# A change to a kernel

A Trainium2 kernel in raw Bass. Each change is traced through the code before it is run; then its result is given, and at the end why.

## The inputs

From the reference program:

~~~python
kernel_name = 'mk_seq_postln_d1_jaxref_r4_73cf97'
~~~

The reference program's inputs, by name, type and shape:

~~~text
L0_attn_hidden_states: float32 [2, 1024, 512]
L0_attn_Wq: float32 [512, 2048]
L0_attn_Wk: float32 [512, 2048]
L0_attn_Wv: float32 [512, 2048]
L0_attn_Wo: float32 [2048, 512]
L0_ffn_w_router: float32 [512]
L0_ffn_wq: float32 [512, 2048]
L0_ffn_bq: float32 [2048]
L0_ffn_wk: float32 [512, 1024]
L0_ffn_bk: float32 [1024]
L0_ffn_wv: float32 [512, 1024]
L0_ffn_bv: float32 [1024]
L0_ffn_wo: float32 [2048, 512]
L0_ffn_w_gate: float32 [512, 2048]
L0_ffn_w_up: float32 [512, 2048]
L0_ffn_w_down: float32 [2048, 512]
L0_ffn_ln1_w: float32 [512]
L0_ffn_ln2_w: float32 [512]
~~~

## The kernel

This version passes the check below. Parts that the changes do not touch are left out, as marked.

~~~python
from contextlib import ExitStack
import numpy as np
import concourse.bass as bass
from concourse import mybir
F32 = mybir.dt.float32
F32R = mybir.dt.float32r
BF16 = mybir.dt.bfloat16
I32 = mybir.dt.int32
ALU = mybir.AluOpType
ACT = mybir.ActivationFunctionType
AX = mybir.AxisListType.X
P = 128
NB, T, D = 2, 1024, 512
KT = D // P
TT = T // P
HD = 128
NH = 16
BLK = 64
HG = 2
NG = NH // HG
GW = HG * HD
PIECE = KT * GW
SCALE = float(HD) ** -0.5
NEG = -1e30
LN_EPS, RMS_EPS = 1e-5, 1e-6
KSEL = T // 8
NKV = 8
FF = 2048
NSEL = NB * KSEL
SPLIT_SLOTS, RAW_SLOTS = 5, 3
O_SLOTS = 3
QKV_ORDER = (("q", 0), ("k", 0), ("v", 0), ("q", 1), ("q", 2), ("k", 1), ("v", 1), ("q", 3))
class Signal:
    def __init__(self, sem):
        self.sem, self.count = sem, 0
class Queue:
    def __init__(self):
        self.items, self.reached = [], {}
    def wait(self, *tokens):
        for token in tokens:
            if token is None:
                continue
            sig, value = token
            if self.reached.get(sig, 0) < value:
                self.reached[sig] = value
                self.items.append(("wait", sig.sem, value))
    def do(self, fn, signal=None, by=1):
        if signal is None:
            self.items.append(("run", fn, None, 0))
            return None
        signal.count += by
        self.items.append(("run", fn, signal.sem, by))
        return signal, signal.count
    def replay(self, eng):
        for item in self.items:
            if item[0] == "wait":
                eng.wait_ge(item[1], item[2])
            else:
                ins = item[1](eng)
                if item[2] is not None:
                    ins.then_inc(item[2], item[3])
def strided(ap, offset, step, count, width):
    return bass.AP(tensor=ap.tensor, offset=ap.offset + offset,
                   ap=[list(ap.ap[0]), [step, count], [1, width]])
def build(nc, x, Wq, Wk, Wv, Wo, w_router, wq, bq, wk, bk, wv, bv, wo, w_gate, w_up, w_down,
          ln1_w, ln2_w, rope, out):
    with ExitStack() as ctx:
        def sb(name, shape, dt=F32):
            return ctx.enter_context(nc.sbuf_tensor(name, shape, dt))
        def bank(name):
            return ctx.enter_context(nc.psum_tensor(name, [P, 512], F32))
        def signal(name):
            return Signal(ctx.enter_context(nc.semaphore(name)))
        y_dram = [nc.dram_tensor(f"y_dram{b}", [T, D], F32, kind="Internal").ap() for b in range(NB)]
        NHEADS = NB * NH
        XT_N, QK_N, V_N, PT_N, O_N = KT * T, T, TT * GW, TT * 3 * P, T
# ... lines 77 to 83 left out
        def carve(offset, *shape):
            n = int(np.prod(shape))
            view = arena[:, offset:offset + n]
            if len(shape) == 2:
                return view.rearrange("p (a b) -> p a b", a=shape[0])
            if len(shape) == 3:
                return view.rearrange("p (a b c) -> p a b c", a=shape[0], b=shape[1])
            return view
# ... lines 92 to 94 left out
        vv = [carve(start["v"] + i * V_N, TT, GW) for i in range(2)]
        pT = [carve(start["pT"] + i * PT_N, TT * 3 * P) for i in range(2)]
        oT = [[carve(start["oT"] + (2 * s + i) * O_N, T) for i in range(2)] for s in range(O_SLOTS)]
        wsp = [[carve(start["w"] + (2 * s + i) * PIECE, PIECE) for i in range(2)] for s in range(SPLIT_SLOTS)]
        yacc = sb("yacc", [P, TT, D])
        wraw = [sb(f"wraw{i}", [P, PIECE]) for i in range(RAW_SLOTS)]
        prob = [sb(f"prob{i}", [P, 3 * P]) for i in range(2)]
        work = [sb(f"work{i}", [P, D]) for i in range(6)]
        ident = sb("ident", [P, P])
        mask_l = sb("mask_l", [P, P], BF16)
        mask_r = sb("mask_r", [P, P], BF16)
        stat = sb("stat", [P, 64])
        router = sb("router", [P, D])
        proj = [bank("proj0"), bank("proj1")]
        sbank = [bank("s0"), bank("s1")]
        tbank = bank("tp")
        obank = [bank("o0"), bank("o1")]
        ybank = bank("y")
        pe, dve, act, pool, sp = Queue(), Queue(), Queue(), Queue(), Queue()
        const_ready = signal("const_ready")
        raw_loaded = [signal(f"raw_loaded{i}") for i in range(RAW_SLOTS)]
        w_hi_done, w_lo_done, w_lo_done_dve = signal("w_hi_done"), signal("w_lo_done"), signal("w_lo_done_dve")
        x_loaded = [signal(f"x_loaded{i}") for i in range(2)]
        x_turned, x_hi_done, x_lo_done = signal("x_turned"), signal("x_hi_done"), signal("x_lo_done")
        projected, proj_hi_done, proj_lo_done = (signal("projected"), signal("proj_hi_done"),
                                                 signal("proj_lo_done"))
        scored, max_done, negmax_done, exp_done, recip_done, norm_done = (
            signal("scored"), signal("max_done"), signal("negmax_done"), signal("exp_done"),
            signal("recip_done"), signal("norm_done"))
# ... lines 124 to 139 left out
        pe.wait(consts, t)
        def three_passes(out_ap, pairs, start, stop, tail_signal=None, skip=False):
            tok = None
            n = len(pairs)
            for i, (l, r) in enumerate(pairs):
                for j, (a, b) in enumerate(((0, 0), (0, 1), (1, 0))):
                    last = i == n - 1 and j == 2
                    tok = pe.do(lambda e, a=l[a], b=r[b], s=start and i == 0 and j == 0, f=stop and last:
                                e.matmul(out_ap, a, b, start=s, stop=f, skip_group_check=skip),
                                tail_signal if last else None)
            return tok
        def split_from_psum(src, hi, lo, ready, hi_sig, lo_sig, *free):
            act.wait(ready, *free)
            t_hi = act.do(lambda e: e.activation(hi, src, ACT.Copy), hi_sig)
            dve.wait(ready, t_hi, *free)
            t_lo = dve.do(lambda e: e.tensor_tensor(lo, src, hi.bitcast(F32), ALU.subtract), lo_sig)
            return t_hi, t_lo
        stream = []
        def columns(w, c):
            return w[:, c * GW:(c + 1) * GW].rearrange("(k p) n -> p k n", p=P)
        def rows(w, c):
            return w[c * GW:(c + 1) * GW, :].rearrange("(k p) n -> p k n", p=P)
        for b in range(NB):
            for g in range(NG):
                stream += [(("q", b, g), columns(Wq, g)), (("v", b, g), columns(Wv, g)),
                           (("k", b, g), columns(Wk, g))]
                G = b * NG + g
# ... lines 167 to 184 left out
        lo_queue = [lambda n: pool]
        def load_next():
            while issued[0] < len(stream) and free_slots and (issued[0] < RAW_SLOTS or issued[0] - RAW_SLOTS in raw_free):
                n = issued[0]
                slot_of[n], split_used[n] = free_slots.pop(0)
                _, src = stream[n]
                raw = wraw[n % RAW_SLOTS]
                sp.wait(*raw_free.get(n - RAW_SLOTS, ()))
                dst = raw[:].rearrange("p (k n) -> p k n", k=src.shape[1])
                loaded[n] = sp.do(lambda e, dst=dst, src=src: e.dma_start(dst, src), raw_loaded[n % RAW_SLOTS], 16)
                issued[0] += 1
        def split_next():
            n = issued[1]
            raw, (hi, lo) = wraw[n % RAW_SLOTS], wsp[slot_of[n]]
            act.wait(loaded[n], split_used[n])
            t_hi = act.do(lambda e: e.activation(hi, raw[:], ACT.Copy), w_hi_done)
            eng = lo_queue[0](n)
# ... lines 202 to 208 left out
        def split_loaded(upto):
            while issued[1] < min(upto, issued[0]):
                split_next()
        def piece(key):
            n = number[key]
            split_loaded(n + 1)
            pe.wait(*split_tokens[n])
            return wsp[slot_of[n]]
        def retire(key, token):
            free_slots.append((slot_of[number[key]], token))
            load_next()
        proj_free = [(), ()]
        proj_turn = [0]
        def take_proj(i=None):
            if i is None:
                i = proj_turn[0] % 2
                proj_turn[0] += 1
            pe.wait(*proj_free[i])
            return i
        work_free = [None] * 6
        xT_ready = {}
        xT_last_use = {}
        def load_x(b, t):
            slot = t % 2
            sp.wait(work_free[slot])
            return sp.do(lambda e: e.dma_start(work[slot][:], x[b, t * P:(t + 1) * P, :]), x_loaded[slot], 16)
        def turn_x(b, t, bank=1):
            slot = t % 2
            x_in = load_x(b, t)
            i = take_proj(bank)
            pe.wait(x_in)
            for k in range(KT):
                tok = pe.do(lambda e, k=k: e.transpose(proj[i][:, k * P:(k + 1) * P],
                                                       work[slot][:, k * P:(k + 1) * P], ident[:]),
                            x_turned if k == KT - 1 else None)
            work_free[slot] = tok
            src = proj[i][:, :].rearrange("p (k n) -> p k n", k=KT)
            cols = slice(t * P, (t + 1) * P)
            xT_ready[t] = split_from_psum(src, xT[0][:, :, cols], xT[1][:, :, cols], tok,
                                          x_hi_done, x_lo_done, xT_last_use.get(t))
            proj_free[i] = xT_ready[t]
        def load_resid(b, t, free=None):
            sp.wait(free)
            return sp.do(lambda e: e.dma_start(yacc[:, t, :], x[b, t * P:(t + 1) * P, :]), resid_loaded[t], 16)
        CH = 512
        q_ready, k_ready, v_ready = {}, {}, {}
        s_done = {}
        pv_done = {}
        def project_qk(H, which, c):
            b, h = divmod(H, NH)
            w = piece((which, b, h // HG))
            for t in range(c * 4, c * 4 + 4):
                pe.wait(*xT_ready[t])
            i = take_proj(0)
            hcols = slice((h % HG) * HD, (h % HG + 1) * HD)
            w4 = [half.rearrange("p (k n) -> p k n", k=KT) for half in w]
            cols = slice(c * CH, (c + 1) * CH)
            pairs = [([w4[0][:, k, hcols], w4[1][:, k, hcols]], [xT[0][:, k, cols], xT[1][:, k, cols]])
                     for k in range(KT)]
            three_passes(proj[i][:, :], pairs[:KT // 2], True, False)
            yield
            tok = three_passes(proj[i][:, :], pairs[KT // 2:], False, True, projected)
            for t in range(c * 4, c * 4 + 4):
                xT_last_use[t] = tok
            dst = qT if which == "q" else kT
            last_reader = s_done.get((H - 1, {("q", 0): 3, ("q", 1): 7, ("k", 0): 4, ("k", 1): 7}[which, c]))
            ready = split_from_psum(proj[i][:, :], dst[0][:, cols], dst[1][:, cols], tok,
                                    proj_hi_done, proj_lo_done, last_reader)
            proj_free[i] = ready
            (q_ready if which == "q" else k_ready)[H, c] = ready
            if h % HG == HG - 1 and c == 1:
                retire((which, b, h // HG), tok)
        def project_v(G, t):
            b, g = divmod(G, NG)
            w = piece(("v", b, g))
            pe.wait(*xT_ready[t])
            i = take_proj(1)
            w4 = [half.rearrange("p (k n) -> p k n", k=KT) for half in w]
            cols = slice(t * P, (t + 1) * P)
            tok = three_passes(proj[i][:, 0:GW], [([xT[0][:, k, cols], xT[1][:, k, cols]],
                                                   [w4[0][:, k, :], w4[1][:, k, :]]) for k in range(KT)],
                               True, True, projected)
            xT_last_use[t] = tok
            last_reader = pv_done.get((HG * G - 1, t))
            ready = split_from_psum(proj[i][:, 0:GW], vv[0][:, t, :], vv[1][:, t, :], tok,
                                    proj_hi_done, proj_lo_done, last_reader)
            proj_free[i] = ready
            v_ready[G, t] = ready
            if t == TT - 1:
                retire(("v", b, g), tok)
        def key_tiles(i):
            return list(range(max(i - 1, 0), min(i + 2, TT)))
        s_free = [None, None]
        prob_free = [None, None]
        normed = {}
# ... lines 304 to 326 left out
        def softmax(H, i):
# ... lines 328 to 335 left out
            t = dve.do(lambda e: e.tensor_scalar(nm, mx, -SCALE, None, ALU.mult), negmax_done)
            act.wait(t, prob_free[u % 2])
            t = act.do(lambda e: e.activation(pr[:, 0:n], sbank[s][:, 0:n], ACT.Exp, bias=nm, scale=SCALE,
                                              accum_out=sm), exp_done)
            s_free[s] = t
            normed[H, i] = (t, pr, sm, rc, n)
        def normalise(H, i):
            t, pr, sm, rc, n = normed[H, i]
            dve.wait(t)
            t = dve.do(lambda e: e.reciprocal(rc, sm), recip_done)
            dve.wait(t)
            normed[H, i] = dve.do(lambda e: e.tensor_scalar(pr[:, 0:n], pr[:, 0:n], rc, None, ALU.mult), norm_done)
        def turn_probs(H, i):
            u = H * TT + i
            pr = prob[u % 2]
            js = key_tiles(i)
            pe.wait(normed[H, i], *t_free[0])
            for m, j in enumerate(js):
                tok = pe.do(lambda e, m=m: e.transpose(tbank[:, m * P:(m + 1) * P], pr[:, m * P:(m + 1) * P],
                                                       ident[:]), turned if j == js[-1] else None)
            prob_free[u % 2] = tok
            n = len(js)
            src = tbank[:, 0:n * P].rearrange("p (m q) -> p m q", m=n)
            o = js[0] * 3 * P + (i - js[0] + 1) * P
            dst = [strided(pT[z], o, 2 * P, n, P) for z in range(2)]
            pt_ready[H, i] = split_from_psum(src, dst[0], dst[1], tok, pt_hi_done, pt_lo_done,
                                             *(pv_done.get((H - 1, j)) for j in js))
            t_free[0] = pt_ready[H, i]
# ... lines 364 to 366 left out
        def weigh_values(H, j):
            G, h = H // HG, H % NH
            pe.wait(*v_ready[G, j], *pt_ready[H, min(j + 1, TT - 1)])
            hc = slice((H % HG) * HD, (H % HG + 1) * HD)
            v_ = [vv[z][:, j, hc] for z in range(2)]
            tiles = key_tiles(j)
            for half in (0, 1):
                mine = [i for i in tiles if i // 4 == half]
                if not mine:
                    continue
                first = (half == 0 and j == 0) or (half == 1 and j == 3)
                if first:
                    pe.wait(*o_free[half])
                o = j * 3 * P + (mine[0] - j + 1) * P
                n = len(mine) * P
                c = (mine[0] % 4) * P
                last = (half == 0 and j == 4) or (half == 1 and j == TT - 1)
                tok = three_passes(obank[half][:, c:c + n],
                                   [(v_, [pT[z][:, o:o + n] for z in range(2)])], first, last,
                                   attended, skip=True)
                if last:
                    slot = H % O_SLOTS
                    cols = slice(half * CH, half * CH + CH)
                    o_ready[H, half] = split_from_psum(obank[half][:, :], oT[slot][0][:, cols],
                                                       oT[slot][1][:, cols], tok, o_hi_done, o_lo_done,
                                                       wo_done.get((H - O_SLOTS) // HG))
                    o_free[half] = o_ready[H, half]
            pv_done[H, j] = tok
        y_free = [None]
        y_sum = {}
        def project_out(G, t):
            b, g = divmod(G, NG)
            w = piece(("o", b, g))
            w2 = [half.rearrange("p (k n) -> p k n", k=HG) for half in w]
            for hl in range(HG):
                pe.wait(*o_ready[HG * G + hl, t // 4])
            pe.wait(y_free[0])
            cols = slice(t * P, (t + 1) * P)
            tok = three_passes(ybank[:, :], [([oT[(HG * G + hl) % O_SLOTS][z][:, cols] for z in range(2)],
                                              [w2[z][:, hl, :] for z in range(2)]) for hl in range(HG)],
                               True, True, y_made)
            dve.wait(tok, y_sum[b, t])
            y_sum[b, t] = y_free[0] = dve.do(
                lambda e: e.tensor_tensor(yacc[:, t, :], ybank[:, :], yacc[:, t, :], ALU.add), y_added)
            if t == TT - 1:
                wo_done[G] = tok
                retire(("o", b, g), tok)
        def scratch(name, n=1, dt=F32):
            return sb(name, [P, n], dt)
# ... lines 416 to 419 left out
        low = scratch("low", P, BF16)
        column = scratch("column", P, BF16)
# ... lines 422 to 427 left out
        rank, before = scratch("rank", TT), scratch("before", TT)
        chosen = scratch("chosen", TT, BF16)
        place = work[5][:].bitcast(BF16)
# ... lines 431 to 456 left out
        ln_step, rstd_step, layer2_step = signal("ln_step"), signal("rstd_step"), signal("layer2_step")
        act_step, pe_step = signal("act_step"), signal("pe_step")
        y_stored = [signal(f"y_stored{t}") for t in range(TT)]
        out_stored = [signal(f"out_stored{i}") for i in range(2)]
        def dve_then(fn, sig=None):
            t = dve.do(fn, sig or ln_step)
            dve.wait(t)
            return t
        def inverse_root(after, dst, buf, src, mult, eps):
            pool.wait(after, dve_small)
            t = pool.do(lambda e: e.tensor_scalar(buf, src, mult, eps, ALU.mult, ALU.add), rstd_step)
            pool.wait(t)
            return pool.do(lambda e: e.tensor_tensor(dst, buf, neg_half[:], ALU.pow), rstd_step)
        def moments(src, i):
            dve_then(lambda e: e.bn_stats(bn_out[i][:], src))
            return dve_then(lambda e: e.bn_aggr(mv[i][:], bn_out[i][:]))
        scored_tile = {}
        plain = []
        rstd_read = [None, None]
        def finish_layer1(b, t):
            i = t % 2
            row = yacc[:, t, :]
            dve.wait(y_sum[b, t])
            stats = moments(row, i)
            r = inverse_root(stats, rstd[i][:], tmp[i][:], mv[i][:, 1:2], 1.0, LN_EPS)
            yield
            dve.wait(r)
            normal = dve_then(lambda e: e.tensor_scalar(row, row, mv[i][:, 0:1], rstd[i][:], ALU.subtract, ALU.mult))
            sp.wait(normal)
            stored = sp.do(lambda e: e.dma_start(y_dram[b][t * P:(t + 1) * P, :], row), y_stored[t], 16)
            dve.wait(bcast)
            scored_tile[b, t] = dve.do(lambda e: e.tensor_tensor_reduce(
                products[:], row, router[:], 1.0, 0.0, ALU.mult, ALU.add, score[:, b * TT + t:b * TT + t + 1]), ln_step)
            if b + 1 == NB:
                plain.append(finish_plain(b, t, stored))
            else:
                yield from finish_plain(b, t, stored)
        def finish_plain(b, t, stored):
# ... lines 495 to 501 left out
            dve_then(lambda e: e.tensor_scalar(rstd[i][:], rstd[i][:], 2.0, None, ALU.mult))
            dve.wait(work_free[2 + i])
            t2 = dve.do(lambda e: e.tensor_scalar(work[2 + i][:], row, mv[i][:, 0:1], rstd[i][:], ALU.subtract,
                                                  ALU.mult), ln_step)
# ... lines 506 to 512 left out
        selected = {}
        bank1_free = [True]
        rope_read = []
        def choose(b):
# ... lines 517 to 520 left out
            def take(n):
                if tail:
                    pe.wait(*o_free[n % 2])
                    return obank[n % 2]
                return proj[take_proj(1)]
            def give(n, token):
                if tail:
                    o_free[n % 2] = (token,)
                else:
                    proj_free[1] = (token,)
            for half in range(2):
# ... lines 532 to 535 left out
                for a in range(4):
                    c = own[4 * half + a]
                    wide = bass.AP(tensor=c.tensor, offset=c.offset, ap=[list(c.ap[0]), [0, P]])
                    tok = pe.do(lambda e, dst=dst, a=a, wide=wide: e.transpose(dst[:, a * P:(a + 1) * P], wide,
                                                                               ident[:]), pe_step)
                act.wait(tok, work_free[3 + half])
                t = act.do(lambda e, half=half, dst=dst: e.activation(rows_all[half][:], dst[:, :], ACT.Copy), act_step)
                give(half, t)
                row_tok.append(t)
            yield
            dve.wait(*row_tok, dve_small, pool_small, work_free[2], work_free[5], *(scored_tile[b, a] for a in range(TT)))
            junk = [work[2], work[5]]
            def count(k, a, half, lo, hi, op):
                if lo < hi:
                    dve_then(lambda e: e.tensor_scalar(junk[half][:, lo:hi], rows_all[half][:, lo:hi], own[a], None,
                                                       op, ALU.add, accum_out=counts[:, k * TT + a:k * TT + a + 1]),
                             layer2_step)
            for a in range(TT):
                split = a * P
                for half in range(2):
                    base = half * 512
# ... lines 557 to 560 left out
                    elif cut == 512:
                        count(half, a, half, 0, 512, ALU.is_ge)
                    else:
                        count(half, a, half, 0, 512, ALU.is_gt)
                if not tail or a % 4 == 3:
                    yield
            dve_then(lambda e: e.tensor_tensor(rank[:], counts[:, 0:TT], counts[:, TT:2 * TT], ALU.add), layer2_step)
            dve_then(lambda e: e.tensor_tensor(rank[:], rank[:], counts[:, 2 * TT:3 * TT], ALU.add), layer2_step)
            for a in range(TT):
                half, c = divmod(a * P, 512)
                dve_then(lambda e, a=a, half=half, c=c: e.scalar_tensor_tensor(
                    junk[half][:, 0:P], rows_all[half][:, c:c + P], own[a], low[:], ALU.is_equal, ALU.mult,
                    accum_out=counts[:, a:a + 1]), layer2_step)
                if not tail and a % 2:
                    yield
            t = dve_then(lambda e: e.tensor_tensor(rank[:], rank[:], counts[:, 0:TT], ALU.add), layer2_step)
            work_free[2] = work_free[3] = work_free[4] = work_free[5] = t
            t = dve_then(lambda e: e.tensor_scalar(chosen[:], rank[:], float(KSEL), None, ALU.is_lt), layer2_step)
            while not (tail or bank1_free[0]):
                yield
            dst2 = take(0)
            pe.wait(t, pool_small, dve_small)
            pe.do(lambda e: e.matmul(dst2[:, 0:TT], upper[:], chosen[:], start=True, stop=False,
                                     skip_group_check=True))
            for a in range(TT - 1):
                c = chosen[:, a:a + 1]
                wide = bass.AP(tensor=c.tensor, offset=c.offset, ap=[list(c.ap[0]), [0, TT - 1 - a]])
                tok = pe.do(lambda e, a=a, wide=wide: e.matmul(dst2[:, a + 1:TT], ones_bf[:], wide, start=False,
                                                               stop=a == TT - 2, skip_group_check=True), pe_step)
            yield
            dve.wait(tok)
            t = dve_then(lambda e: e.tensor_copy(before[:], dst2[:, 0:TT]), layer2_step)
            give(0, t)
            for a in range(TT):
                t = dve_then(lambda e, a=a: e.tensor_scalar(place[:, a * P:(a + 1) * P], column[:], before[:, a:a + 1],
                                                            None, ALU.is_ge), layer2_step)
            while not (tail or bank1_free[0]):
                yield
            dst3 = take(1)
            pe.wait(t)
            for a in range(TT):
# ... lines 602 to 620 left out
        NT = NSEL
# ... lines 622 to 629 left out
        A_SLOTS = 8
        aT = [[carve(start["xT"] + (2 * s + z) * NT, NT) for z in range(2)] for s in range(A_SLOTS)]
        ln_loaded = signal("ln_loaded")
        ln_here = [None]
        def load_ln(slot, src):
            sp.wait(work_free[slot])
            ln_here[0] = sp.do(lambda e: e.dma_start(work[slot][:], bass.AP(
                tensor=src.tensor, offset=src.offset, ap=[[0, P], [1, D]])), ln_loaded, 16)
        def rms_norm(b, src, weight, dst, free, after, buf):
            dve.wait(after, free)
            t = dve_then(lambda e: e.tensor_tensor_reduce(dst, src, src, 1.0, 0.0, ALU.mult, ALU.add, buf),
                         layer2_step)
            r = inverse_root(t, buf, buf, buf, 1.0 / D, RMS_EPS)
            yield
            dve.wait(r, ln_here[0])
            return_tok[0] = dve_then(lambda e: e.scalar_tensor_tensor(dst, src, buf, work[weight][:], ALU.mult,
                                                                      ALU.mult), layer2_step)
            work_free[weight] = return_tok[0]
        return_tok = [None]
        def transpose_rows(src, ready, dst_hi, dst_lo, *free):
            i = take_proj()
            pe.wait(ready)
            for k in range(KT):
                tok = pe.do(lambda e, k=k: e.transpose(proj[i][:, k * P:(k + 1) * P], src[:, k * P:(k + 1) * P],
                                                       ident[:]), pe_step if k == KT - 1 else None)
            view = proj[i][:, :].rearrange("p (k n) -> p k n", k=KT)
            ready = split_from_psum(view, dst_hi, dst_lo, tok, act_step, layer2_step, *free)
            proj_free[i] = ready
            return tok, ready
        h_ready = {}
# ... lines 660 to 662 left out
        last_qkv = {}
        def routed_in(b):
            load_ln(4, ln1_w)
            dve.wait(selected[b], bcast)
            g = gate[:, 4 * b:4 * b + 4]
            t = dve_then(lambda e: e.tensor_tensor_reduce(products[:], x_sel[b][:], router[:], 1.0, 0.0, ALU.mult,
                                                          ALU.add, g[:, 0:1]), layer2_step)
            act.wait(t)
            t = act.do(lambda e: e.activation(g[:, 1:2], g[:, 0:1], ACT.Exp, scale=-1.0), act_step)
            yield from rms_norm(b, x_sel[b][:], 4, work[5][:], work_free[5], t, g[:, 3:4])
            ready = return_tok[0]
            dve_then(lambda e: e.tensor_scalar(g[:, 1:2], g[:, 1:2], 1.0, None, ALU.add), layer2_step)
            dve_then(lambda e: e.reciprocal(g[:, 1:2], g[:, 1:2]), layer2_step)
            dve_then(lambda e: e.tensor_scalar(g[:, 2:3], g[:, 1:2], -1.0, 1.0, ALU.mult, ALU.add), layer2_step)
            work_free[5], h_ready[b] = transpose_rows(work[5], ready, hT[0], hT[1], wo_done[NB * NG - 2],
                                                      last_qkv.get(b - 1))
        def project2(b, which, c):
            bias = dict(q=bq, k=bk, v=bv)[which]
            bs = c % 2
            sp.wait(work_free[bs])
            loaded = sp.do(lambda e: e.dma_start(work[bs][:], bass.AP(
                tensor=bias.tensor, offset=bias.offset + c * 512, ap=[[0, P], [1, 512]])), bias_loaded[bs], 16)
            i = take_proj()
            for half in range(2):
                key = (which + "2", b, 2 * c + half)
                w4 = [z.rearrange("p (k n) -> p k n", k=KT) for z in piece(key)]
                pe.wait(*h_ready[b])
                tok = three_passes(proj[i][:, half * GW:(half + 1) * GW],
                                   [([hT[0][:, k, :], hT[1][:, k, :]], [w4[0][:, k, :], w4[1][:, k, :]])
                                    for k in range(KT)], half == 0, half == 1, projected, skip=True)
                retire(key, tok)
            last_qkv[b] = tok
            dve.wait(tok, loaded)
            t = dve_then(lambda e: e.tensor_tensor(work[bs][:], proj[i][:, :], work[bs][:], ALU.add), layer2_step)
            proj_free[i] = (t,)
            if which == "v":
                hi, lo = (v2[z][:, b, c * 512:(c + 1) * 512] for z in range(2))
                act.wait(t, pv_done[NHEADS - 1, TT - 1])
                t_hi = act.do(lambda e: e.activation(hi, work[bs][:], ACT.Copy), act_step)
                dve.wait(t_hi)
                t_lo = dve.do(lambda e: e.tensor_tensor(lo, work[bs][:], hi.bitcast(F32), ALU.subtract), layer2_step)
                work_free[bs] = t_lo
                qkv_ready[which, b, c] = (t_hi, t_lo)
                return
            a, m = 2 + bs, 4 + bs
            cosf = rope_sel[:, 0:HD]
            sinf = rope_sel[:, HD:2 * HD]
            def over_heads(ap, n):
                return bass.AP(tensor=ap.tensor, offset=ap.offset, ap=[list(ap.ap[0]), [0, 4], [1, n]])
            heads = work[bs][:].rearrange("p (h d) -> p h d", h=4)
            by_cos = work[a][:].rearrange("p (h d) -> p h d", h=4)
            by_sin = work[m][:].rearrange("p (h d) -> p h d", h=4)
            pool.wait(t, work_free[a], selected[b])
            tc = pool.do(lambda e: e.tensor_tensor(by_cos, heads, over_heads(cosf, HD), ALU.mult), rope_done)
            dve.wait(work_free[m], selected[b])
            H2 = HD // 2
            dve.do(lambda e: e.tensor_tensor(by_sin[:, :, 0:H2], heads[:, :, H2:HD], over_heads(sinf[:, 0:H2], H2),
                                             ALU.mult), layer2_step)
            t = dve_then(lambda e: e.tensor_tensor(by_sin[:, :, H2:HD], heads[:, :, 0:H2],
                                                   over_heads(sinf[:, H2:HD], H2), ALU.mult), layer2_step)
            dve.wait(tc)
            t = dve_then(lambda e: e.tensor_tensor(work[m][:], work[a][:], work[m][:], ALU.add), layer2_step)
            work_free[bs] = work_free[a] = t
            rope_read[:] = [t, tc]
            yield
            dst = q2T if which == "q" else k2T
            views = [dst[z][:, 4 * c:4 * c + 4, b * P:(b + 1) * P] for z in range(2)]
            work_free[m], qkv_ready[which, b, c] = transpose_rows(
                work[m], t, views[0], views[1], pv_done[NHEADS - 1, TT - 1])
        p2_free = [None]
        prob2_free = [None, None]
        o2_ready = {}
        def attend2(b, n):
            nk = (b + 1) * P
            s = n % 2
            pr = work[s]
            pe.wait(s_free[s], *qkv_ready["q", b, n // 2])
            for bb in range(b + 1):
                pe.wait(*qkv_ready["k", bb, n // 4])
            for h in range(2):
                three_passes(sbank[s][:, h * nk:(h + 1) * nk],
                             [([q2T[z][:, 2 * n + h, b * P:(b + 1) * P] for z in range(2)],
                               [k2T[z][:, n, 0:nk] for z in range(2)])], h == 0, False, skip=True)
                tok = pe.do(lambda e, h=h: e.matmul(sbank[s][:, (h + 1) * nk - P:(h + 1) * nk], ident_bf[:], causal[:],
                                                    start=False, stop=h == 1, skip_group_check=True), scored)
            c = s * 8
            mx, nm, sm, rc = (stat[:, 16 + c + 2 * j:16 + c + 2 * j + 2] for j in range(4))
            dve.wait(tok)
            src = sbank[s][:, 0:2 * nk].rearrange("p (h k) -> p h k", h=2)
            dve_then(lambda e: e.tensor_reduce(mx, src, AX, ALU.max), layer2_step)
            t = dve_then(lambda e: e.tensor_scalar(nm, mx, -SCALE, None, ALU.mult), layer2_step)
            act.wait(t, work_free[s])
            for h in range(2):
                t = act.do(lambda e, h=h: e.activation(pr[:, h * nk:(h + 1) * nk], sbank[s][:, h * nk:(h + 1) * nk],
                                                       ACT.Exp, bias=nm[:, h:h + 1], scale=SCALE,
                                                       accum_out=sm[:, h:h + 1]), exp_done)
            s_free[s] = t
            yield
            dve.wait(t)
            dve_then(lambda e: e.reciprocal(rc, sm), layer2_step)
            wide = bass.AP(tensor=rc.tensor, offset=rc.offset, ap=[list(rc.ap[0]), [1, 2], [0, nk]])
            pv = pr[:, 0:2 * nk].rearrange("p (h k) -> p h k", h=2)
            t = dve_then(lambda e: e.tensor_tensor(pv, pv, wide, ALU.mult), layer2_step)
            pe.wait(t, *t_free[0])
            for kt in range(b + 1):
                for h in range(2):
                    tok = pe.do(lambda e, kt=kt, h=h: e.transpose(
                        tbank[:, (2 * kt + h) * P:(2 * kt + h + 1) * P],
                        pr[:, h * nk + kt * P:h * nk + (kt + 1) * P], ident[:]), pe_step)
            work_free[s] = tok
            w = 2 * P * (b + 1)
            ready = t_free[0] = split_from_psum(tbank[:, 0:w], p2T[0][:, 0:w], p2T[1][:, 0:w], tok, act_step,
                                                layer2_step, p2_free[0])
            yield
            pe.wait(*ready, y_free[0])
            for bb in range(b + 1):
                pe.wait(*qkv_ready["v", bb, n // 4])
            tok = three_passes(ybank[:, 0:2 * P],
                               [([v2[z][:, kt, n * HD:(n + 1) * HD] for z in range(2)],
                                 [p2T[z][:, kt * 2 * P:(kt + 1) * 2 * P] for z in range(2)])
                                for kt in range(b + 1)], True, True, attended)
            p2_free[0] = tok
            src2 = ybank[:, 0:2 * P].rearrange("p (h q) -> p h q", h=2)
            views = [o2T[z][:, 2 * n:2 * n + 2, b * P:(b + 1) * P] for z in range(2)]
            o2_ready[b, n] = split_from_psum(src2, views[0], views[1], tok, act_step, layer2_step,
                                             wo_done[NB * NG - 1])
            y_free[0] = o2_ready[b, n][1]
        def output2(c):
            w2 = [z.rearrange("p (k n) -> p k n", k=HG) for z in piece(("o2", 0, c))]
            for b in range(NB):
                if c == 0:
                    pe.wait(*o_free[b])
                pe.wait(*o2_ready[b, c])
                tok = three_passes(obank[b][:, :], [([o2T[z][:, 2 * c + h, b * P:(b + 1) * P] for z in range(2)],
                                                     [w2[z][:, h, :] for z in range(2)]) for h in range(HG)],
                                   c == 0, c == NH // HG - 1, pe_step)
            retire(("o2", 0, c), tok)
            return tok
        h2_ready = []
        x1_tiles = {}
        def residual2(b, tok):
            dst = work[4 + b][:]
            x1_tiles[b] = dst
            dve.wait(tok, work_free[4 + b])
            dve_then(lambda e: e.tensor_tensor(dst, obank[b][:, :], x_sel[b][:], ALU.add), layer2_step)
            h = work[b][:]
            yield from rms_norm(b, dst, 2, h, work_free[b], None, gate[:, 4 * b + 3:4 * b + 4])
            work_free[b], ready = transpose_rows(h, return_tok[0], h2T[0][:, :, b * P:(b + 1) * P],
                                      h2T[1][:, :, b * P:(b + 1) * P], wo_done[NB * NG - 1])
            h2_ready.extend(ready)
        a_ready, a_used = {}, {}
        def gate_up(c):
# ... lines 815 to 817 left out
            for f in range(2):
# ... lines 819 to 825 left out
                wt = work[ft % 2]
                act.wait(tok, work_free[ft % 2])
                t = act.do(lambda e, i=i, wt=wt: e.activation(wt[:, 0:NT], proj[i][:, 0:NT], ACT.Silu), act_step)
                dve.wait(t)
# ... lines 830 to 832 left out
                hi, lo = aT[ft % A_SLOTS]
                act.wait(t, a_used.get(ft - A_SLOTS), *last_attend2)
                t_hi = act.do(lambda e, hi=hi, wt=wt: e.activation(hi, wt[:, NT:2 * NT], ACT.Copy), act_step)
                pool.wait(t_hi, t)
# ... lines 837 to 858 left out
        def finish_layer2(b, tok):
# ... lines 860 to 869 left out
            t = dve_then(lambda e: e.tensor_scalar(pr, pr, mv[b][:, 0:1], rstd[b][:], ALU.subtract, ALU.mult),
                         layer2_step)
            pool.wait(t, *((sig, sig.count) for sig in out_stored))
            pool.do(lambda e: e.indirect_dma_start(
                out=out.rearrange("b t d -> (b t) d"), in_=pr, in_offset=None,
                out_offset=bass.IndirectOffsetOnAxis(ap=row_index[b][:, 0:1], axis=0)), scattered, 16)
        running = []
        def tick():
            for gen in list(running):
                if next(gen, running) is running:
                    running.remove(gen)
        def drain(*gens):
            for gen in gens:
                for _ in gen:
                    pass
        lo_queue[0] = lambda n: dve if n % 2 else pool
        for t in range(TT):
            turn_x(0, t, t % 2)
            if t == 0:
                load_next()
        for t in range(TT):
            y_sum[0, t] = load_resid(0, t)
        for which in "qk":
            for c in range(2):
                drain(project_qk(0, which, c))
        for t in range(4):
            project_v(0, t)
        lo_queue[0] = lambda n: pool
        END = NHEADS * TT
        FIRST_STEPS = (3, 5, 7, 9, 11, 12, 13, 14)
        qk_gen = None
        for u in range(END + 15):
            H, i = divmod(u, TT)
            r, G = u % (HG * TT), u // (HG * TT)
            was_loaded = issued[0]
            bank1_free[0] = 4 <= r < 11 and G not in (NG - 1,)
# ... lines 906 to 927 left out
            if u < END:
                normalise(H, i)
            if u >= 3 and u - 3 < END:
                weigh_values(*divmod(u - 3, TT))
            if 4 <= r < 12 and 1 <= G:
                project_out(G - 1, r - 4)
                if (G - 1) % NG == NG - 1:
                    running.append(finish_layer1((G - 1) // NG, r - 4))
            if u == NG * HG * TT + 15:
                running.append(choose(0))
            if u == END - 3:
                running.append(routed_in(0))
            if u == END:
                lo_queue[0] = lambda n: dve if n % 3 == 0 else pool
            if u - END in FIRST_STEPS:
                running.append(project2(0, *QKV_ORDER[FIRST_STEPS.index(u - END)]))
            split_loaded(was_loaded)
        lo_queue[0] = lambda n: dve if n % 2 else pool
        def step(*gens):
            was_loaded = issued[0]
            tick()
            for gen in gens:
                if next(gen, running) is not running:
                    running.append(gen)
            split_loaded(was_loaded)
        choosing = choose(1)
        running.append(choosing)
        for c in range(NKV):
            step(attend2(0, c))
        while running:
            step()
        drain(routed_in(1))
        for k in range(16):
            if k >= 8:
                tok = output2(k - 8) if k - 8 <= 3 else None
            new = []
            if k < 8:
                new.append(project2(1, *QKV_ORDER[k]))
            if 4 <= k < 12:
                new.append(attend2(1, k - 4))
            step(*new)
            if k == 10:
                load_ln(2, ln2_w)
            if k >= 12:
                tok = output2(k - 8)
        last_attend2.append(p2_free[0])
        rest = [residual2(b, tok) for b in range(NB)]
        step(*rest)
        step()
        for c in range(FF // GW):
            gate_up(c)
# ... lines 979 to 981 left out
        tok = down(FF // GW - 1)
        while running:
            step()
        for b in range(NB):
            finish_layer2(b, tok)
        pool.wait((scattered, scattered.count))
        sp.wait(*((sig, sig.count) for sig in y_stored + out_stored))
        block = ctx.enter_context(nc.Block())
        @block.sync
        def _(e):
            sp.replay(e)
        @block.tensor
        def _(e):
            pe.replay(e)
        @block.vector
        def _(e):
            dve.replay(e)
        @block.scalar
        def _(e):
            act.replay(e)
        @block.gpsimd
        def _(e):
            pool.replay(e)
_INS = ["L0_attn_hidden_states", "L0_attn_Wq", "L0_attn_Wk", "L0_attn_Wv", "L0_attn_Wo",
# ... lines 1006 to 1008 left out
def rope_table():
    inv_freq = (1.0 / np.float32(10000.0) ** (np.arange(0, HD, 2, dtype=np.float32) / np.float32(HD)))
    ang = np.arange(T, dtype=np.float32)[:, None] * inv_freq.astype(np.float32)
    c, s = np.cos(ang.astype(np.float64)), np.sin(ang.astype(np.float64))
    return np.concatenate([c, c, -s, s], axis=1).astype(np.float32)
def kernel(**inputs):
# ... lines 1015 to 1018 left out
    for name in _INS:
        a = np.ascontiguousarray(inputs[name])
        arrays[f"in_{name}"] = a
        args.append(nc.dram_tensor(f"in_{name}", a.shape, mybir.dt.from_np(a.dtype), kind="ExternalInput").ap())
    arrays["rope"] = rope_table()
    args.append(nc.dram_tensor("rope", arrays["rope"].shape, F32, kind="ExternalInput").ap())
    out = nc.dram_tensor("out", (NB, T, D), F32, kind="ExternalOutput").ap()
# ... lines 1026 to 1029 left out
~~~

## The check

Each version is built for the chip and then run in the instruction-level simulator with its race detector on. The run must end, and the outputs must be finite and agree with the reference within bounds. A version can fail by a data race, a semaphore race, a deadlock, NaN or inf, wrong values, a read of memory that it has not written, or a refusal by the build. The simulator fills memory that was never written with NaN and refuses most reads of bytes that still belong to an earlier tile. The race detector takes semaphore waits and drains, with what follows from them, as order. Queue order serves between TensorE's matmuls and transposes, except in the row-tile case below; on another engine it does not order a compute instruction's write after an earlier compute instruction's read, whatever the distance. It also counts as data races, when nothing orders them, two engines on one PSUM bank and 32-partition quadrant, reads included; two matmuls from different row tiles of one tiling mode into one bank and quadrant; and two Pool instructions in which different Q7 cores both read or both write the same 16 partitions, the cores being counted from each operand's start partition. A wait on an engine's compute instruction covers its earlier compute instructions. Most reads of SBUF or PSUM bytes last written under another tensor's name are refused, padding included.

## Change 1, to the kernel above

~~~diff
--- before.py
+++ after.py
@@ -114,7 +114,7 @@
         const_ready = signal("const_ready")
         raw_loaded = [signal(f"raw_loaded{i}") for i in range(RAW_SLOTS)]
         w_hi_done, w_lo_done, w_lo_done_dve = signal("w_hi_done"), signal("w_lo_done"), signal("w_lo_done_dve")
-        x_loaded = [signal(f"x_loaded{i}") for i in range(2)]
+        x_loaded = [signal(f"x_loaded{i}") for i in range(6)]
         x_turned, x_hi_done, x_lo_done = signal("x_turned"), signal("x_hi_done"), signal("x_lo_done")
         projected, proj_hi_done, proj_lo_done = (signal("projected"), signal("proj_hi_done"),
                                                  signal("proj_lo_done"))
@@ -228,13 +228,13 @@
         work_free = [None] * 6
         xT_ready = {}
         xT_last_use = {}
-        def load_x(b, t):
-            slot = t % 2
+        def load_x(b, t, slots):
+            slot = t % slots
             sp.wait(work_free[slot])
             return sp.do(lambda e: e.dma_start(work[slot][:], x[b, t * P:(t + 1) * P, :]), x_loaded[slot], 16)
-        def turn_x(b, t, bank=1):
-            slot = t % 2
-            x_in = load_x(b, t)
+        def turn_x(b, t, bank=1, slots=2, x_in=None):
+            slot = t % slots
+            x_in = x_in or load_x(b, t, slots)
             i = take_proj(bank)
             pe.wait(x_in)
             for k in range(KT):
@@ -343,8 +343,8 @@
             t, pr, sm, rc, n = normed[H, i]
             dve.wait(t)
             t = dve.do(lambda e: e.reciprocal(rc, sm), recip_done)
-            dve.wait(t)
-            normed[H, i] = dve.do(lambda e: e.tensor_scalar(pr[:, 0:n], pr[:, 0:n], rc, None, ALU.mult), norm_done)
+            act.wait(t)
+            normed[H, i] = act.do(lambda e: e.activation(pr[:, 0:n], pr[:, 0:n], ACT.Copy, scale=rc), norm_done)
         def turn_probs(H, i):
             u = H * TT + i
             pr = prob[u % 2]
@@ -545,9 +545,13 @@
             yield
             dve.wait(*row_tok, dve_small, pool_small, work_free[2], work_free[5], *(scored_tile[b, a] for a in range(TT)))
             junk = [work[2], work[5]]
+            turn, turn_tok = [0], [None, None]
             def count(k, a, half, lo, hi, op):
                 if lo < hi:
-                    dve_then(lambda e: e.tensor_scalar(junk[half][:, lo:hi], rows_all[half][:, lo:hi], own[a], None,
+                    turn[0] += 1
+                    z = turn[0] % 2
+                    dve.wait(turn_tok[z])
+                    turn_tok[z] = dve.do(lambda e: e.tensor_scalar(junk[z][:, lo:hi], rows_all[half][:, lo:hi], own[a], None,
                                                        op, ALU.add, accum_out=counts[:, k * TT + a:k * TT + a + 1]),
                              layer2_step)
             for a in range(TT):
@@ -564,15 +568,17 @@
                         count(half, a, half, 0, 512, ALU.is_gt)
                 if not tail or a % 4 == 3:
                     yield
+            dve.wait((layer2_step, layer2_step.count))
             dve_then(lambda e: e.tensor_tensor(rank[:], counts[:, 0:TT], counts[:, TT:2 * TT], ALU.add), layer2_step)
             dve_then(lambda e: e.tensor_tensor(rank[:], rank[:], counts[:, 2 * TT:3 * TT], ALU.add), layer2_step)
             for a in range(TT):
                 half, c = divmod(a * P, 512)
-                dve_then(lambda e, a=a, half=half, c=c: e.scalar_tensor_tensor(
-                    junk[half][:, 0:P], rows_all[half][:, c:c + P], own[a], low[:], ALU.is_equal, ALU.mult,
+                dve.do(lambda e, a=a, half=half, c=c: e.scalar_tensor_tensor(
+                    junk[half][:, c:c + P], rows_all[half][:, c:c + P], own[a], low[:], ALU.is_equal, ALU.mult,
                     accum_out=counts[:, a:a + 1]), layer2_step)
                 if not tail and a % 2:
                     yield
+            dve.wait((layer2_step, layer2_step.count))
             t = dve_then(lambda e: e.tensor_tensor(rank[:], rank[:], counts[:, 0:TT], ALU.add), layer2_step)
             work_free[2] = work_free[3] = work_free[4] = work_free[5] = t
             t = dve_then(lambda e: e.tensor_scalar(chosen[:], rank[:], float(KSEL), None, ALU.is_lt), layer2_step)
@@ -592,7 +598,7 @@
             t = dve_then(lambda e: e.tensor_copy(before[:], dst2[:, 0:TT]), layer2_step)
             give(0, t)
             for a in range(TT):
-                t = dve_then(lambda e, a=a: e.tensor_scalar(place[:, a * P:(a + 1) * P], column[:], before[:, a:a + 1],
+                t = dve.do(lambda e, a=a: e.tensor_scalar(place[:, a * P:(a + 1) * P], column[:], before[:, a:a + 1],
                                                             None, ALU.is_ge), layer2_step)
             while not (tail or bank1_free[0]):
                 yield
@@ -676,9 +682,10 @@
             dve_then(lambda e: e.tensor_scalar(g[:, 2:3], g[:, 1:2], -1.0, 1.0, ALU.mult, ALU.add), layer2_step)
             work_free[5], h_ready[b] = transpose_rows(work[5], ready, hT[0], hT[1], wo_done[NB * NG - 2],
                                                       last_qkv.get(b - 1))
-        def project2(b, which, c):
+        def project2(b, n):
+            which, c = QKV_ORDER[n]
             bias = dict(q=bq, k=bk, v=bv)[which]
-            bs = c % 2
+            bs = n % 2
             sp.wait(work_free[bs])
             loaded = sp.do(lambda e: e.dma_start(work[bs][:], bass.AP(
                 tensor=bias.tensor, offset=bias.offset + c * 512, ap=[[0, P], [1, 512]])), bias_loaded[bs], 16)
@@ -725,6 +732,7 @@
             work_free[bs] = work_free[a] = t
             rope_read[:] = [t, tc]
             yield
+            yield
             dst = q2T if which == "q" else k2T
             views = [dst[z][:, 4 * c:4 * c + 4, b * P:(b + 1) * P] for z in range(2)]
             work_free[m], qkv_ready[which, b, c] = transpose_rows(
@@ -757,6 +765,7 @@
                                                        ACT.Exp, bias=nm[:, h:h + 1], scale=SCALE,
                                                        accum_out=sm[:, h:h + 1]), exp_done)
             s_free[s] = t
+            yield
             yield
             dve.wait(t)
             dve_then(lambda e: e.reciprocal(rc, sm), layer2_step)
@@ -883,20 +892,23 @@
                 for _ in gen:
                     pass
         lo_queue[0] = lambda n: dve if n % 2 else pool
+        x_in = [load_x(0, t, 6) for t in range(4)]
+        load_next()
+        x_in += [load_x(0, t, 6) for t in range(4, 6)]
         for t in range(TT):
-            turn_x(0, t, t % 2)
-            if t == 0:
-                load_next()
+            turn_x(0, t, t % 2, 6, x_in[t] if t < 6 else None)
+            if t == 3:
+                drain(project_qk(0, "q", 0))
         for t in range(TT):
             y_sum[0, t] = load_resid(0, t)
-        for which in "qk":
-            for c in range(2):
-                drain(project_qk(0, which, c))
+        for which, c in (("k", 0), ("q", 1), ("k", 1)):
+            drain(project_qk(0, which, c))
         for t in range(4):
             project_v(0, t)
         lo_queue[0] = lambda n: pool
         END = NHEADS * TT
-        FIRST_STEPS = (3, 5, 7, 9, 11, 12, 13, 14)
+        NORM_STEPS = [4 + 3 * t // 2 for t in range(TT)]
+        FIRST_STEPS = (3, 5, 7, 8, 9, 10, 11, 12)
         qk_gen = None
         for u in range(END + 15):
             H, i = divmod(u, TT)
@@ -931,16 +943,18 @@
                 weigh_values(*divmod(u - 3, TT))
             if 4 <= r < 12 and 1 <= G:
                 project_out(G - 1, r - 4)
-                if (G - 1) % NG == NG - 1:
-                    running.append(finish_layer1((G - 1) // NG, r - 4))
-            if u == NG * HG * TT + 15:
+                if G - 1 == NB * NG - 1:
+                    running.append(finish_layer1(NB - 1, r - 4))
+            if u - 16 * NG in NORM_STEPS:
+                running.append(finish_layer1(0, NORM_STEPS.index(u - 16 * NG)))
+            if u == NG * HG * TT + 18:
                 running.append(choose(0))
             if u == END - 3:
                 running.append(routed_in(0))
             if u == END:
                 lo_queue[0] = lambda n: dve if n % 3 == 0 else pool
             if u - END in FIRST_STEPS:
-                running.append(project2(0, *QKV_ORDER[FIRST_STEPS.index(u - END)]))
+                running.append(project2(0, FIRST_STEPS.index(u - END)))
             split_loaded(was_loaded)
         lo_queue[0] = lambda n: dve if n % 2 else pool
         def step(*gens):
@@ -950,26 +964,31 @@
                 if next(gen, running) is not running:
                     running.append(gen)
             split_loaded(was_loaded)
-        choosing = choose(1)
-        running.append(choosing)
-        for c in range(NKV):
-            step(attend2(0, c))
-        while running:
+        running.append(choose(1))
+        pairs = iter(range(NKV))
+        for c in range(5):
+            step(attend2(0, next(pairs)))
+        while len(selected) < NB:
             step()
-        drain(routed_in(1))
-        for k in range(16):
-            if k >= 8:
-                tok = output2(k - 8) if k - 8 <= 3 else None
+        step(routed_in(1), attend2(0, next(pairs)))
+        step(attend2(0, next(pairs)))
+        while NB - 1 not in h_ready:
+            step()
+        for k in range(17):
             new = []
+            if k == 0:
+                new.append(attend2(0, next(pairs)))
             if k < 8:
-                new.append(project2(1, *QKV_ORDER[k]))
-            if 4 <= k < 12:
-                new.append(attend2(1, k - 4))
+                new.append(project2(1, k))
+            if 5 <= k < 13:
+                new.append(attend2(1, k - 5))
+            if k >= 9 and k - 9 <= 3:
+                tok = output2(k - 9)
             step(*new)
-            if k == 10:
+            if k == 11:
                 load_ln(2, ln2_w)
-            if k >= 12:
-                tok = output2(k - 8)
+            if k >= 13:
+                tok = output2(k - 9)
         last_attend2.append(p2_free[0])
         rest = [residual2(b, tok) for b in range(NB)]
         step(*rest)
~~~

### Trace

**Step 1. Hunks in order.**
- `x_loaded` grows from 2 to 6 semaphores. `load_x` and `turn_x` take `slots`, so `work[0..5]` can hold x tiles.
- `normalise`: the in-place scaling of `pr` moves from `dve` to `act`, with `scale=rc`.
- `choose`: `count` alternates `junk[z]` with a two-deep wait. The `scalar_tensor_tensor` loop writes disjoint `junk[half][:, c:c+P]` without waits, and the `place` loop drops its waits.
- `project2(b, n)`: `bs = n % 2` replaces `c % 2`, and there is one more `yield` before the transposes of `work[m]`.
- `attend2`: one more `yield` after the exps that write `pr = work[s]`.
- - Start-up: four x loads go first, then `load_next()`, then two more x loads; `project_qk(0,"q",0)` runs after t=3.
- Main loop: `NORM_STEPS`, `choose(0)` at +18, new `FIRST_STEPS`.
- Tail: the interleaving of `routed_in(1)`, `attend2` and `project2(1,k)` is rewritten.

**Step 2. x loads.** t=0..5 use slots 0..5, each with `x_loaded[t]` at 16. For t=6, `load_x` does `sp.wait(work_free[0])`, the token of t=0's last transpose, and that transpose came after PE waited for 16. The semaphore then goes to 32, and t=7 does the same with slot 1. `x_in[t]` is a non-empty tuple, so `or` keeps it. `work_free[2..5]` now hold PE tokens, which later users wait for. Closed by `work_free[slot] = tok`.

**Step 3. Early `project_qk(0,"q",0)`.** It needs `xT_ready[0..3]`, all set by t=3, and piece 0, whose load was issued by the `load_next()` before the loop. It takes bank 0 after `proj_free[0]` from t=2. `turn_x(4)` then waits for the new `proj_free[0]`. Closed.

**Step 4. `normalise` on ScalarE.** Does the in-place write follow the exp? `dve.wait(t)` on the exp precedes the reciprocal, and `act.wait(t)` waits for the reciprocal, so yes. The scale is a [P,1] SBUF pointer operand, which the Trainium skill's ScalarE page allows. `turn_probs` waits for `normed[H, i]`, now an ACT token. The exp two units later waits for `prob_free[u % 2]`, which follows those transposes, and the next reciprocal on that slot follows that exp. The stat indices in `softmax` are left out; on the printed lines this closes.

**Step 5. `choose`.** Counts 1 and 3 share `junk[1]`, and `dve.wait(turn_tok[z])` orders them. The rank add follows `dve.wait((layer2_step, layer2_step.count))`, which covers every count. The STT writes are disjoint: a=0..3 take columns 0,128,256,384 of `junk[0]`, and a=4..7 the same of `junk[1]`. Each writes its own `counts` column, and a wait on the full count follows. `pe.wait(t)` on the last `place` write covers the earlier ones. Part of `choose` is left out, but the printed accesses close.

**Step 6. Norm steps.** NORM_STEPS = 4,5,7,8,10,11,13,14. `project_out(7,t)` comes at 128+4+t, never later than 128+4+3t//2, so `y_sum[0,t]` is set. Tiles of equal `t % 2` are 3 steps apart instead of 2. `choose(0)` remains 4 steps after the last one. `finish_plain` is partly left out. Nothing printed breaks.

**Step 7. Batch 0 `project2`.** `work_free[m]` is set only at the third resume. Does n+2 start earlier? n=3 is appended at END+8, first runs at END+9, and transposes at END+11. n=5 is appended at END+10 and first runs at END+11, later in the `running` list. The transposes are therefore emitted first. n=7 is finished by the first tail tick, before `choose(1)` in the list. Closed.

**Step 8. `attend2` against itself.** Gen n takes `work[n%2]`. Its first `next` emits the exps. The next tick only moves it from the first `yield` to the second, and the tick after that emits the transposes and `work_free[s] = tok`. `attend2(0,n+2)` started two steps later is run after that tick. Closed for this pair.

**Step 9. `attend2` against `project2(1,·)`: who else writes `work[0]` and `work[1]` in that two-step window?** Tail by hand:
- After `len(selected) == NB`: `step(routed_in(1), attend2(0,5))`. `routed_in(1)` stops at the `yield` in `rms_norm`.
- `step(attend2(0,6))`: the tick finishes `routed_in(1)` and sets `h_ready[1]`. `attend2(0,6)` has s=0. Its exps wait for `work_free[0]`, the token of `attend2(0,4)`'s transposes, and write `work[0]`. It stops at its first `yield`.
- `while NB - 1 not in h_ready` runs zero trips.
- k=0: the tick takes `attend2(0,6)` only to its second `yield`, so `work_free[0]` is still `attend2(0,4)`'s token. `attend2(0,7)` starts with s=1. Then `project2(1,0)` has bs=0: `sp.wait(work_free[bs])` waits for that old token, and `dma_start(work[bs][:], ...)` writes the bias over `work[0]`.

So ACT's exp writes and the bias DMA both wait for the same older PE token and write the same bytes.

**Step 10. Does any other wait order them?** SP's remaining waits come from `load_next`, called by `retire` in the printed lines. Between `attend2(0,6)`'s exps and this DMA no printed piece is retired, and the DMA is the first thing `project2` emits. `split_next` is partly left out, so a load issued inside it cannot be excluded; it would need an unsplit piece in that step. Even if the write pair were ordered that way, the deferred `pv` multiply of `attend2(0,6)`, emitted at k=1, would read bias-plus-projection data instead of probabilities.

**Step 11. Recurrence.** k=1: `project2(1,1)` loads into `work[1]` while `attend2(0,7)` is at its second `yield`. k=6: `project2(1,6)` loads into `work[0]` while `attend2(1,0)`, started at k=5 with s=0, still holds it. k=7 is the same with `work[1]` and `attend2(1,1)`. In the old loop `attend2` had one `yield`, so the tick at the head of the next step emitted the transposes and set `work_free[s]` before the new `project2`. The added `yield` removed that.

**Step 12. Weighing.** The start-up, ScalarE normalising, rank counting and norm schedule close. The tail does not: the bias DMA into `work[bs]` is unordered with the exp writes to `work[s]` at k=0, and it overwrites a held buffer in several trips, by fixed emission order. All tokens refer to instructions emitted earlier, so no deadlock is expected. Wrong values would follow too, but the detector should meet the unordered pair first. The forecast is a data race on `work[0]` in SBUF.

Verdict before the run: it fails with a data race (chance of passing: 4 in 100).

### Result

The version failed with a data race.

~~~text
RaceCondition: Single-core race (core 0)
WRITE(work0) without proper synchronization with prior op WRITE(work0) that updates bias_loaded0 to 80, but this WRITE only waited on bias_loaded0 >= 64. The prior op is SDMA packets on HWDGE queue of SP (qSPDynamicHW) engines 0,1,2,3,4,5,6,7,8,9,10,11,12,13,14,15 (#152 on engine 0).
Prior Instruction I-421 :  SP DMACopy wait:S[pe_step]>=63 out=[dt.float32@work0_set:[[512, 128], [1, 512]]] in=[dt.float32@in_L0_ffn_bq_set:[[0, 128], [1, 512]]] queue=qSPDynamicHW mode=Copy oob_is_err=True cce_op=AluOpType.bypass single_packet=False ant_dge_precooked=True  update:S[bias_loaded0]+=16
Current Instruction I-18331 : ACT Activation wait:S[layer2_step]>=172 out=[dt.float32@work0_set:[[512, 128], [1, 128]], dt.float32@stat_set+20:[[64, 128], [1, 1]]] in=[dt.float32@s0_set:[[512, 128], [1, 128]], dt.float32@stat_set+18:[[64, 128], [1, 1]], 0.08838834764831845, 0] func=ActivationFunctionType.Exp  update:S[exp_done]++1
~~~

## Trying a fix

Step 9 found it. The prior write is the fifth bias load on `bias_loaded0`, `project2(1,0)`, taking it from 64 to 80. The current one is `attend2(0,6)`'s first exp, sums at `stat` 20. The added `yield` in `attend2` leaves `work_free[s]` stale; dropping it also mends Step 11's repeats.

~~~diff
--- before.py
+++ after.py
@@ -767,5 +767,4 @@
             s_free[s] = t
             yield
-            yield
             dve.wait(t)
             dve_then(lambda e: e.reciprocal(rc, sm), layer2_step)
~~~

With one `yield`, the next tick emits the transposes and sets `work_free[s]` before a new `project2` takes that slot. At k=0, 1, 6 and 7 the bias DMA then waits for the right PE token. `project2` releases `work[bs]` in its first step, and its own extra `yield` still ends before slot `m` recurs. Outputs become ready earlier, never later. The remaining risk is a second fault in the rewritten tail or in a left-out line. Chance of passing: 83 in 100.

The patched version passed the check.

The run confirms that dropping the added `yield` in `attend2` removes the race, and that no second fault was hidden behind it. The patched version was not run on a chip. The patch cures the fault and adds no wait. It gives up the extra step between the exps and the normalising and transposes in `attend2`; the rest of the change stays. The hunks passed together, and none is proven alone.

## Why change 1 failed

The rule comes from the message: two writes to the same bytes must be ordered. Between an ACT instruction and a DMA issued from SP, no queue order serves, so here waits have to give that order. A token in `work_free` protects only work that had been emitted when it was recorded.

In the original kernel a single `yield` preceded the transposes, so the next tick set the token before a new `project2` read it. A chip would be harmed (not run): by the code, DVE adds the projection into `work[0]` at k=0, before the `pv` multiply emitted at k=1.

The trace in hindsight. The forecast was right, by the real cause, and step 9 decided it. One detail is false. Step 11 says "In the old loop `attend2` had one `yield`"; the printed kernel has two, of which one precedes the transposes. The words "With one `yield`" in the try have to be read in the same way: the patched `attend2` again has two, one of them before the transposes. Step 7 rests on the tick's place in left-out lines, steps 4 to 6 partly on left-out parts of `softmax`, `choose` and `finish_plain`. Step 10's doubt about `split_next` is settled: no wait ordered the pair. The other collisions named in step 11, at k=1, 6 and 7, go with the same repair. The patched version keeps the steps that closed.

To carry over. When a `yield` is added between a buffer's write and the line that records its release token, replay the scheduler's ticks and check which token every other user of that buffer picks up meanwhile.
